# A change to a kernel

A Trainium2 kernel in raw Bass. Each change is traced through the code before it is run; then its result is given, and at the end why.

## The inputs

From the reference program:

~~~python
kernel_name = 'mk_cond_resid_d2_seqx_r2_8f828c'
~~~

The reference program's inputs, by name, type and shape:

~~~text
x: float32 [128, 128, 512]
cond_1024: float32 [128, 512]
mask_Bx1x1xS_ff0: float32 [128, 1, 1, 128]
L0_cond_c_attn_w: float32 [512, 1536]
L0_cond_c_attn_b: float32 [1536]
L0_cond_c_proj_w: float32 [512, 512]
L0_cond_c_proj_b: float32 [512]
L0_cond_uk_w: float32 [512, 512]
L0_cond_uk_b: float32 [512]
L0_cond_uv_w: float32 [512, 512]
L0_cond_uv_b: float32 [512]
L1_cond_weight: float32 [1, 512, 512, 1]
~~~

## The kernel

This version passes the check below. Parts that the changes do not touch are left out, as marked.

~~~python
from contextlib import ExitStack
import concourse.bass as bass
from concourse import mybir
ALU = mybir.AluOpType
ACT = mybir.ActivationFunctionType
F32 = mybir.dt.float32
F32R = mybir.dt.float32r
P = 128
NB = 128
PAIRS = NB // 2
E = 512
NC = E // P
HD = 32
HC = P // HD
H = E // HD
KEYS = P + 1
IMG = P
KPAD = KEYS + 1
MASK_OUT = -10000.0
LOWEST = -3.4e38
QSCALE = float(HD) ** -0.5
WSCALE = float(E) ** -0.5
EPS = 1e-8
class Pair:
    def __init__(self, k):
        self.k = k
    def at(self, d):
        return Pair(self.k + d)
    @property
    def slot(self):
        return self.k % 2
    def count(self, per, n):
        return self.k * per + n
    def dma(self, n=1):
        return (self.k // 2 + n) * 16
    def batch(self):
        return 2 * self.k
def build(nc, x, xt, condT_in, ysc_in, mask, wqkv, bqkv, wproj, bproj, ukT_in, uvT_in, uv_b, biases_in, l1T_in, out):
    x_v = x.rearrange("b s e -> s b e")
    out_v = out.rearrange("b s e -> s b e")
    vrow_dram = nc.dram_tensor("v_rows", [NB, E], F32, kind="Internal").ap()
    pblocks = [nc.dram_tensor(f"p_blocks{b}", [P, HC, H * HD], F32, kind="Internal").ap() for b in range(2)]
    with ExitStack() as ctx:
        def sb(name, shape, dt=F32):
            return ctx.enter_context(nc.sbuf_tensor(name, shape, dt))
        def sem(name):
            return ctx.enter_context(nc.semaphore(name))
# ... lines 48 to 60 left out
        dnorm = sb("dnorm", [P, NB, NC])
# ... lines 62 to 64 left out
        xb = sb("xb", [P, 2, 2, E])
# ... lines 66 to 71 left out
        S = [sb(f"S{b}", [P, H, KEYS]) for b in range(2)]
# ... lines 73 to 77 left out
        yx_hi = sb("yx_hi", [P, NC, 2, P], F32R)
        yx_lo = sb("yx_lo", [P, NC, 2, P], F32R)
# ... lines 80 to 90 left out
        att = ctx.enter_context(nc.psum_tensor("att", [P, 4, 512], F32))
        A = ctx.enter_context(nc.psum_tensor("A", [P, 2, 512], F32))
        B = ctx.enter_context(nc.psum_tensor("B", [P, 2, 512], F32))
        qbias, kbias, ukbias, uvbias = (biases[:, n, :] for n in range(4))
        def chunks_of(t):
            return t.rearrange("p (c n) -> p c n", c=NC)
# ... lines 97 to 114 left out
        ident_ready, mask_zero, k_zero = sem("ident_ready"), sem("mask_zero"), sem("k_zero")
# ... lines 116 to 124 left out
        stored = [sem(f"stored{n}") for n in range(2)]
# ... lines 126 to 129 left out
        khi_done, qhi_done, v_kept = sem("khi_done"), sem("qhi_done"), sem("v_kept")
        s_done, s_kept = sem("s_done"), sem("s_kept")
        causal_step, causal_ready = sem("causal_step"), sem("causal_ready")
        floor_done = sem("floor_done")
# ... lines 134 to 140 left out
        p_placed = [sem(f"p_placed{b}") for b in range(2)]
        turned = sem("turned")
        turned_act, turned_dve = sem("turned_act"), sem("turned_dve")
        av_done = sem("av_done")
        ahi_done, alo_done = sem("ahi_done"), sem("alo_done")
        proj_done = sem("proj_done")
        xb_done = sem("xb_done")
        x1_done = sem("x1_done")
        yx_done = sem("yx_done")
        yhi_done, ylo_done = sem("yhi_done"), sem("ylo_done")
        l1_done = sem("l1_done")
        out_done = sem("out_done")
        late = att[:, 2:4]
        y_hi, y_lo = k_hi[:, :, :, 0:P], k_lo[:, :, :, 0:P]
        def turned_bank(b, c):
            return att[:, 2 + c % 2, :]
        def turned_heads(b, c):
            return turned_bank(b, c).rearrange("p (h i q) -> p i h q", h=HC, i=HC), pT[b][:, :, HC * c:HC * c + HC, :]
        block = ctx.enter_context(nc.Block())
        def columns(unit, c):
            return unit[:, c // 2, 256 * (c % 2):256 * (c % 2) + 256]
        def run_pairs(step):
            for k in range(PAIRS):
                step(Pair(k), k > 0, k < PAIRS - 1)
        LAST = Pair(PAIRS - 1)
        ROUNDS = (range(0, 3), range(3, 6), range(6, 8))
        KIMG, VROW, VIMG, DN = range(4)
        BANKS = att[:, 0, :], A[:, 0, :], A[:, 1, :], att[:, 2, :]
        def chunked(u):
            return BANKS[u].rearrange("p (c n) -> p c n", c=NC)
        @block.sync
        def _(sp):
            def load_x(p):
                sp.dma_start(xin[:], x_v[:, bass.ds(p.batch(), 2), :]).then_inc(x_loaded, 16)
            def load_xt(p):
                sp.dma_start(xT[:].rearrange("p c b t -> p (c b t)"), xt[p.k]).then_inc(xt_loaded, 16)
            def load_mask(p):
                rows = mask[bass.ds(p.batch(), 2), 0, 0, :].partition_broadcast(P)
                sp.dma_start(maskb[:, p.slot, :, 0:P], rows).then_inc(mask_loaded[p.slot], 16)
            def load_vrow(p):
                rows = vrow_dram[bass.ds(p.batch(), 2), :].partition_broadcast(P)
                sp.dma_start(vrow[:], rows).then_inc(vrow_loaded, 16)
            w_v = wqkv.rearrange("(c p) n -> p c n", p=P)
            def load_w(m):
                for half in range(2):
                    n = slice(2 * half, 2 * half + 2)
                    sp.dma_start(w_stage[m][:, n, :], w_v[:, n, w_columns[m]]).then_inc(w_loaded[2 * m + half], 16)
# ... lines 188 to 209 left out
            def place_p(p, b):
                sp.wait_ge(blocks_done, p.count(2, b + 1))
                if p.k:
                    sp.wait_ge(p_placed[b], p.count(64, 0))
                sp.dma_start(pblocks[b], pB[b][:].rearrange("p j h q -> p j (h q)")).then_inc(p_sent[b], 16)
            def take_p(p, b):
                sp.wait_ge(p_sent[b], p.count(16, 16))
                if p.k:
                    sp.wait_ge(av_done, p.at(-1).count(2, b + 1))
                if p.k == 0:
                    sp.wait_ge(unit_done, DN + 1)
                for j in range(HC):
                    sp.dma_start(pT[b][HD * j:HD * j + HD].rearrange("a i h q -> a i (h q)"),
                                 pblocks[b][:, j, :].rearrange("(i a) f -> a i f", i=HC)).then_inc(p_placed[b], 16)
            def store(q):
                sp.wait_ge(out_done, q.count(2, 2))
                sp.dma_start(out_v[:, bass.ds(q.batch(), 2), :], xb[:, q.slot]).then_inc(stored[q.slot], 16)
            def step(p, back, ahead):
                if p.k > 1:
                    store(p.at(-2))
                if not ahead:
                    return
                if ahead:
                    if back:
                        sp.wait_ge(max_done, p.at(-1).count(2, 2))
                    load_mask(p.at(1))
                    sp.wait_ge(v_kept, p.count(2, 2))
                    load_vrow(p.at(1))
                if p.k + 2 < PAIRS:
                    sp.wait_ge(xlo_done, p.at(1).count(1, 1))
                    load_xt(p.at(2))
                place_p(p, 0)
                take_p(p, 0)
                place_p(p, 1)
                if ahead:
                    sp.wait_ge(xb_done, p.count(1, 1))
                    load_x(p.at(1))
                take_p(p, 1)
            run_pairs(step)
            store(LAST.at(-1))
            for a in range(2):
                cols = slice(2 * P * a, 2 * P * a + 2 * P)
                sp.wait_ge(out_done, LAST.count(2, a + 1))
                sp.dma_start(out_v[:, bass.ds(LAST.batch(), 2), cols],
                             xb[:, LAST.slot, :, cols]).then_inc(stored[LAST.slot], 16)
            for n in range(2):
                sp.wait_ge(stored[n], 16 * (PAIRS // 2 + (n == LAST.slot)))
        @block.gpsimd
        def _(pool):
            nc.gpsimd.memset(ident0[:], 0.0).then_inc(ident_ready, 1)
            pool.wait_ge(ident_ready, 1)
            nc.gpsimd.affine_select(out=ident[:], in_=ident0[:], compare_op=ALU.not_equal, fill=1.0, base=0,
                                    pattern=[[-1, P]], channel_multiplier=1).then_inc(ident_ready, 1)
            nc.gpsimd.memset(maskb[:, :, :, IMG:KEYS], 0.0).then_inc(mask_zero, 1)
            for t in (k_hi, k_lo):
                nc.gpsimd.memset(t[:, :, :, KEYS:KPAD].bitcast(F32), 0.0).then_inc(k_zero, 1)
            nc.gpsimd.memset(causal_scale[:], QSCALE).then_inc(causal_step, 1)
            nc.gpsimd.memset(causal_floor[:], 0.0).then_inc(causal_step, 1)
            pool.wait_ge(causal_step, 2)
# ... lines 269 to 272 left out
            def floor_mask(p):
                pool.wait_ge(mask_loaded[p.slot], p.dma())
                rows = maskb[:, p.slot, :, 0:P]
                nc.gpsimd.tensor_tensor(rows, rows, causal_floor[:].unsqueeze(1).to_broadcast([P, 2, P]),
                                        ALU.add).then_inc(floor_done, 1)
            def scale_y(q, b):
                pool.wait_ge(x1_done, q.count(2, b + 1))
                nc.gpsimd.tensor_tensor(
                    yx[:, :, b, :], xb[:, q.slot, b].rearrange("p (c l) -> p c l", c=NC),
                    ysc[:, q.batch() + b, :].unsqueeze(2).to_broadcast([P, NC, P]),
                    ALU.mult).then_inc(yx_done, 1)
            def keep_xT_lo(p):
                pool.wait_ge(xhi_done, p.count(1, 1))
                nc.gpsimd.tensor_tensor(xT_lo[:, p.slot], xT[:], xT_hi[:, p.slot].bitcast(F32),
                                        ALU.subtract).then_inc(xlo_done, 1)
            def normalize(p, b, chunks):
                pool.wait_ge(rz_done, p.count(2, b + 1))
                for c in chunks:
                    heads = slice(HC * c, HC * c + HC)
                    s = S[b][:, heads, 0:P]
                    nc.gpsimd.tensor_tensor(s, s, rz[:, b, heads].unsqueeze(2).to_broadcast([P, HC, P]),
                                            ALU.mult).then_inc(norm_done, 1)
            def add_bias(p):
                pool.wait_ge(x_loaded, p.count(16, 16))
                if p.k == 0:
                    pool.wait_ge(rows_loaded, 16 * 3)
                    pool.wait_ge(w_lo_done, 6)
                if p.k > 1:
                    pool.wait_ge(stored[p.slot], p.at(-2).dma())
                nc.gpsimd.tensor_tensor(xb[:, p.slot], xin[:],
                                        pbias[:].unsqueeze(1).to_broadcast([P, 2, E]), ALU.add).then_inc(xb_done, 1)
            keep_xT_lo(Pair(0))
            floor_mask(Pair(0))
            def square_weights():
                pool.wait_ge(ysc_loaded, 16)
                y_chunks = ysc[:].rearrange("p b c -> p c b")
                nc.gpsimd.tensor_tensor(ysq, y_chunks, y_chunks, ALU.mult).then_inc(wsq_done, 1)
                pool.wait_ge(l_loaded, 16)
                pool.wait_ge(unit_done, KIMG + 1)
                for c in range(NC):
                    nc.gpsimd.tensor_tensor(w_sq[:, c], l_stage[:, c], l_stage[:, c], ALU.mult).then_inc(wsq_done, 1)
            def refine_demod_root():
                pool.wait_ge(dn_step, 2)
                nc.gpsimd.tensor_tensor(dn_r, dn_t, dn_t, ALU.mult).then_inc(dn_newton, 1)
                pool.wait_ge(dn_newton, 1)
                nc.gpsimd.tensor_tensor(dn_r, dn_r, dn_u, ALU.mult).then_inc(dn_newton, 1)
                pool.wait_ge(dn_newton, 2)
                nc.gpsimd.tensor_scalar(dn_r, dn_r, -0.5 * WSCALE, 1.5 * WSCALE, ALU.mult, ALU.add)\
                    .then_inc(dn_newton, 1)
                pool.wait_ge(dn_newton, 3)
                nc.gpsimd.tensor_tensor(dnorm[:].rearrange("p b d -> p d b"), dn_t, dn_r,
                                        ALU.mult).then_inc(dn_newton, 1)
            square_weights()
            def step(p, back, ahead):
                if ahead:
                    keep_xT_lo(p.at(1))
                if p.k == 1:
                    refine_demod_root()
                normalize(p, 0, range(NC))
                if back:
                    scale_y(p.at(-1), 0)
                if ahead:
                    normalize(p, 1, range(0, 1))
                if back:
                    scale_y(p.at(-1), 1)
                normalize(p, 1, range(1 if ahead else 0, NC))
                if ahead:
                    floor_mask(p.at(1))
                add_bias(p)
            run_pairs(step)
            scale_y(LAST, 0)
            scale_y(LAST, 1)
        @block.scalar
        def _(act):
            def keep_xT_hi(p):
                act.wait_ge(xt_loaded, p.count(16, 16))
                if p.k > 1:
                    act.wait_ge(v_done, p.at(-2).count(2, 2))
                nc.scalar.activation(xT_hi[:, p.slot], xT[:], ACT.Copy).then_inc(xhi_done, 1)
            def keep_q_hi(p, half):
                act.wait_ge(q_done, p.count(2, half + 1))
                for c in range(2 * half, 2 * half + 2):
                    last = nc.scalar.activation(qc_hi[:, c, :], columns(B, c), ACT.Identity, bias=qbias[:, c:c + 1])
                last.then_inc(qhi_done, 1)
            def keep_k_hi(p):
                act.wait_ge(k_done, p.count(1, 1))
                for c in range(NC):
                    nc.scalar.activation(k_hi[:, c, :, 0:P],
                                         columns(A, c).rearrange("p (b t) -> p b t", b=2), ACT.Identity,
                                         bias=kbias[:, c:c + 1])
                nc.scalar.activation(k_hi[:, :, :, IMG].rearrange("p c b -> p b c"),
                                     kimgT[:, bass.ds(p.batch(), 2), :], ACT.Copy).then_inc(khi_done, 1)
            def exps(p, b, heads):
                if heads[0] == 0:
                    act.wait_ge(max_done, p.count(2, b + 1))
                for h in heads:
                    last = nc.scalar.activation(S[b][:, h, :], S[b][:, h, :], ACT.Exp, bias=nmax[:, b, h:h + 1],
                                                accum_out=zsum[:, b, h:h + 1])
                if h == H - 1:
                    last.then_inc(exp_done, 1)
            def keep_yx_hi(q, b, hi=yx_hi):
                act.wait_ge(yx_done, q.count(2, b + 1))
                nc.scalar.activation(hi[:, :, b], yx[:, :, b], ACT.Copy).then_inc(yhi_done, 1)
            def keep_image(u, dst, bias):
                act.wait_ge(unit_done, u + 1)
                for c in range(NC):
                    last = nc.scalar.activation(dst[:, :, c], chunked(u)[:, c, :], ACT.Identity,
                                                bias=bias[:, c:c + 1])
                last.then_inc(unit_kept, 1)
            def keep_w_hi(m):
                for half in range(2):
                    n = slice(2 * half, 2 * half + 2)
                    act.wait_ge(w_loaded[2 * m + half], 16)
                    nc.scalar.activation(w_hi[:, n, w_columns[m]], w_stage[m][:, n, :], ACT.Copy)\
                        .then_inc(w_hi_done, 1)
            def keep_wp_hi(half):
                n = slice(2 * half, 2 * half + 2)
                act.wait_ge(wp_loaded, 16)
                nc.scalar.activation(wp_hi[:, n, :], wp_stage[:, n, :], ACT.Copy).then_inc(wp_hi_done, 1)
            def keep_l_hi(half):
                n = slice(2 * half, 2 * half + 2)
                act.wait_ge(l_loaded, 16)
                nc.scalar.activation(l_hi[:, n], l_stage[:, n], ACT.Copy).then_inc(l_hi_done, 1)
# ... lines 396 to 401 left out
            act.wait_ge(unit_kept, 1)
            keep_k_hi(Pair(0))
            keep_wp_hi(0)
            keep_q_hi(Pair(0), 0)
            keep_wp_hi(1)
            keep_q_hi(Pair(0), 1)
            def step(p, back, ahead):
                if ahead:
                    keep_xT_hi(p.at(1))
                if not back:
                    keep_l_hi(0)
                    keep_l_hi(1)
                cuts = (12, H) if ahead else (6, 12)
                exps(p, 0, range(0, cuts[0]))
                if back:
                    keep_aT_hi(p.at(-1), 0)
                exps(p, 0, range(cuts[0], cuts[1]))
                if back:
                    keep_aT_hi(p.at(-1), 1)
                if not ahead:
                    exps(p, 0, range(cuts[1], H))
                if not back:
                    keep_image(VIMG, vimgT, uvbias)
                exps(p, 1, range(H))
                if not back:
                    act.wait_ge(dn_step, 1)
                    nc.scalar.activation(dn_r, dn_u, ACT.Sqrt).then_inc(dn_root, 1)
                if back:
                    keep_yx_hi(p.at(-1), 0)
                if ahead:
                    keep_k_hi(p.at(1))
                if back:
                    keep_yx_hi(p.at(-1), 1)
                if ahead:
                    keep_q_hi(p.at(1), 0)
                    keep_q_hi(p.at(1), 1)
            def keep_aT_hi(p, b):
                act.wait_ge(av_done, p.count(2, b + 1))
                for c in range(NC):
                    last = nc.scalar.activation(aT_hi[:, b, c, :], att[:, b, P * c:P * c + P], ACT.Identity,
                                                bias=vimgT[:, p.batch() + b, c:c + 1])
                last.then_inc(ahi_done, 1)
            def keep_turned(b, c):
                act.wait_ge(turned, NC * b + c + 1)
                src, dst = turned_heads(b, c)
                nc.scalar.activation(dst, src, ACT.Copy).then_inc(turned_act, 1)
            run_pairs(step)
            keep_turned(1, 0)
            keep_aT_hi(LAST, 0)
            keep_turned(1, 2)
            keep_aT_hi(LAST, 1)
            keep_yx_hi(LAST, 0, y_hi)
            keep_yx_hi(LAST, 1, y_hi)
        @block.vector
        def _(dve):
            def splits_low(out_ap, in_ap, hi_ap):
                return nc.vector.tensor_tensor(out_ap, in_ap, hi_ap.bitcast(F32), ALU.subtract)
            def keep_k_lo(p):
                dve.wait_ge(khi_done, p.count(1, 1))
                for c in range(NC):
                    nc.vector.scalar_tensor_tensor(
                        out=k_lo[:, c, :, 0:P], in0=columns(A, c).rearrange("p (b t) -> p b t", b=2),
                        scalar=kbias[:, c:c + 1], in1=k_hi[:, c, :, 0:P].bitcast(F32), op0=ALU.add, op1=ALU.subtract)
                nc.vector.tensor_tensor(
                    k_lo[:, :, :, IMG].rearrange("p c b -> p b c"),
                    kimgT[:, bass.ds(p.batch(), 2), :], k_hi[:, :, :, IMG].bitcast(F32).rearrange("p c b -> p b c"),
                    ALU.subtract).then_inc(klo_done, 1)
            def keep_q_lo(p, half):
                dve.wait_ge(qhi_done, p.count(2, half + 1))
                for c in range(2 * half, 2 * half + 2):
                    last = nc.vector.scalar_tensor_tensor(
                        out=qc_lo[:, c, :], in0=columns(B, c), scalar=qbias[:, c:c + 1],
                        in1=qc_hi[:, c, :].bitcast(F32), op0=ALU.add, op1=ALU.subtract)
                last.then_inc(qlo_done, 1)
            def keep_v(p, b):
                dve.wait_ge(vrow_loaded, p.count(16, 16))
                dve.wait_ge(v_done, p.count(2, b + 1))
                nc.vector.tensor_tensor(v[:, p.slot, b, :], B[:, b, :], vrow[:, b, :], ALU.add).then_inc(v_kept, 1)
            def keep_scores(p, r):
                units = ROUNDS[r]
                dve.wait_ge(s_done, p.count(3, r + 1))
                if p.k == 0:
                    dve.wait_ge(causal_ready, 2)
                for b in range(2):
                    kept = [n for n in units if n // NC == b]
# ... lines 487 to 491 left out
                    nc.vector.tensor_tensor(
                        S[b][:, heads, :].rearrange("p (c j) k -> p j c k", j=HC), scores[:, :, :, 0:KEYS],
                        causal_scale[:].unsqueeze(1).unsqueeze(1).to_broadcast([P, HC, len(kept), KEYS]),
                        ALU.mult).then_inc(s_kept, len(kept))
            def row_max(p, b, h0, h1):
                dve.wait_ge(floor_done, p.count(1, 1))
                dve.wait_ge(s_kept, p.count(8, NC * b + (h1 + HC - 1) // HC))
                for h in range(h0, h1):
                    last = nc.vector.tensor_tensor_reduce(
                        out=S[b][:, h, :], in0=S[b][:, h, :], in1=maskb[:, p.slot, b, :], scale=1.0, scalar=LOWEST,
                        op0=ALU.add, op1=ALU.max, accum_out=pmax[:, b, h:h + 1])
                if h1 < H:
                    return
                last.then_inc(rowmax_done, 1)
                dve.wait_ge(rowmax_done, p.count(2, b + 1))
                nc.vector.tensor_scalar(nmax[:, b, :], pmax[:, b, :], -1.0, None, ALU.mult).then_inc(max_done, 1)
            def invert_sum(p, b):
                dve.wait_ge(exp_done, p.count(2, b + 1))
                nc.vector.reciprocal(rz[:, b, :], zsum[:, b, :]).then_inc(rz_done, 1)
            def transpose_blocks(p, b):
                dve.wait_ge(norm_done, p.count(8, 4 * b + 4))
                if p.k:
                    dve.wait_ge(p_sent[b], p.count(16, 0))
                nc.vector.transpose(pB[b][:].rearrange("p j h q -> p h j q"), S[b][:, :, 0:P]).then_inc(blocks_done, 1)
            def first_residual(q, b):
                if b == 0:
                    dve.wait_ge(xb_done, q.count(1, 1))
                dve.wait_ge(proj_done, q.count(2, b + 1))
                nc.vector.tensor_tensor(xb[:, q.slot, b], B[:, b, :], xb[:, q.slot, b], ALU.add).then_inc(x1_done, 1)
            def keep_yx_lo(q, b, hi=yx_hi, lo=yx_lo):
                dve.wait_ge(yhi_done, q.count(2, b + 1))
                splits_low(lo[:, :, b], yx[:, :, b], hi[:, :, b]).then_inc(ylo_done, 1)
            def keep_turned(b, c):
                dve.wait_ge(turned, NC * b + c + 1)
                src, dst = turned_heads(b, c)
                nc.vector.tensor_copy(dst, src).then_inc(turned_dve, 1)
            def demodulate(q, unit):
                for a in range(2):
                    dve.wait_ge(l1_done, q.count(2, a + 1))
                    for d in range(2 * a, 2 * a + 2):
                        for b in range(2):
                            x1 = xb[:, q.slot, b, P * d:P * d + P]
                            last = nc.vector.scalar_tensor_tensor(
                                out=x1, in0=columns(unit, d)[:, P * b:P * b + P],
                                scalar=dnorm[:, q.batch() + b, d:d + 1], in1=x1, op0=ALU.mult, op1=ALU.add)
                    last.then_inc(out_done, 1)
            def keep_aT_lo(p, b):
                dve.wait_ge(ahi_done, p.count(2, b + 1))
                for c in range(NC):
                    last = nc.vector.scalar_tensor_tensor(
                        out=aT_lo[:, b, c, :], in0=att[:, b, P * c:P * c + P],
                        scalar=vimgT[:, p.batch() + b, c:c + 1], in1=aT_hi[:, b, c, :].bitcast(F32),
                        op0=ALU.add, op1=ALU.subtract)
                last.then_inc(alo_done, 1)
            def keep_w_lo(m):
                for half in range(2):
                    n = slice(2 * half, 2 * half + 2)
                    dve.wait_ge(w_hi_done, 2 * m + half + 1)
                    splits_low(w_lo[:, n, w_columns[m]], w_stage[m][:, n, :],
                               w_hi[:, n, w_columns[m]]).then_inc(w_lo_done, 1)
            def keep_wp_lo(half):
                n = slice(2 * half, 2 * half + 2)
                dve.wait_ge(wp_hi_done, half + 1)
                splits_low(wp_lo[:, n, :], wp_stage[:, n, :], wp_hi[:, n, :]).then_inc(wp_lo_done, 1)
            def keep_l_lo(half):
                n = slice(2 * half, 2 * half + 2)
                dve.wait_ge(l_hi_done, half + 1)
                splits_low(l_lo[:, n], l_stage[:, n], l_hi[:, n]).then_inc(l_lo_done, 1)
            def make_vrow():
                dve.wait_ge(unit_done, VROW + 1)
                dve.wait_ge(vrow_ready, 1)
                nc.vector.tensor_tensor(vrow_st, vb_bc, BANKS[VROW], ALU.subtract).then_inc(vrow_ready, 1)
            keep_w_lo(0)
            keep_w_lo(1)
# ... lines 566 to 570 left out
            keep_q_lo(Pair(0), 1)
            dve.wait_ge(rows_loaded, 16 * 3)
            nc.vector.tensor_tensor(vb_bc, vb_bc, uvb_bc, ALU.subtract).then_inc(vrow_ready, 1)
            def take_demod_sum():
                dve.wait_ge(unit_done, DN + 1)
                nc.vector.tensor_scalar(dn_u, chunked(DN), WSCALE * WSCALE, EPS, ALU.mult, ALU.add)\
                    .then_inc(dn_step, 1)
            def invert_demod_root():
                dve.wait_ge(dn_root, 1)
                nc.vector.reciprocal(dn_t, dn_r).then_inc(dn_step, 1)
            def first_step(p):
                keep_scores(p, 0)
# ... lines 583 to 592 left out
                keep_v(p, 1)
                dve.wait_ge(wsq_done, 1 + NC)
                transpose_blocks(p, 0)
                take_demod_sum()
# ... lines 597 to 602 left out
            def step(p, back, ahead):
                if not back:
                    return first_step(p)
                keep_scores(p, 0)
                row_max(p, 0, 0, 6)
                keep_scores(p, 1)
                row_max(p, 0, 6, H)
                keep_scores(p, 2)
                row_max(p, 1, 0, H)
                if not ahead:
                    return last_step(p)
                keep_v(p, 0)
                if back:
                    keep_aT_lo(p.at(-1), 0)
                invert_sum(p, 0)
                if back:
                    keep_v(p, 1)
                    keep_aT_lo(p.at(-1), 1)
                    first_residual(p.at(-1), 0)
                transpose_blocks(p, 0)
                if back:
                    first_residual(p.at(-1), 1)
                invert_sum(p, 1)
                if back:
                    keep_yx_lo(p.at(-1), 0)
                if ahead:
                    keep_k_lo(p.at(1))
                if back:
                    keep_yx_lo(p.at(-1), 1)
                if ahead:
                    keep_q_lo(p.at(1), 0)
                    keep_q_lo(p.at(1), 1)
                transpose_blocks(p, 1)
                if p.k == 1:
                    dve.wait_ge(dn_newton, 4)
                demodulate(p.at(-1), A)
            def last_step(p):
                keep_v(p, 0)
                keep_aT_lo(p.at(-1), 0)
                keep_v(p, 1)
                invert_sum(p, 0)
                keep_aT_lo(p.at(-1), 1)
                first_residual(p.at(-1), 0)
                first_residual(p.at(-1), 1)
                keep_turned(0, 0)
                keep_turned(0, 1)
                invert_sum(p, 1)
                keep_turned(0, 2)
                keep_turned(0, 3)
                keep_turned(1, 1)
                keep_aT_lo(p, 0)
                keep_turned(1, 3)
                keep_yx_lo(p.at(-1), 0)
                keep_yx_lo(p.at(-1), 1)
                keep_aT_lo(p, 1)
                first_residual(p, 0)
                first_residual(p, 1)
                keep_yx_lo(p, 0, y_hi, y_lo)
                keep_yx_lo(p, 1, y_hi, y_lo)
                demodulate(p.at(-1), A)
                demodulate(p, late)
            run_pairs(step)
        @block.tensor
        def _(pe):
            def transpose(out_ap, in_ap):
                return nc.tensor.transpose(out_ap, in_ap, ident[:])
            def three_products(out_ap, lhs_rhs_pairs):
                n = len(lhs_rhs_pairs)
                for i, ((l_h, l_l), (r_h, r_l)) in enumerate(lhs_rhs_pairs):
                    nc.tensor.matmul(out_ap, l_h, r_h, start=(i == 0), stop=False)
                    nc.tensor.matmul(out_ap, l_h, r_l, start=False, stop=False)
                    last = nc.tensor.matmul(out_ap, l_l, r_h, start=False, stop=(i == n - 1))
                return last
            def x_moving(p, n):
                return tuple(t[:, p.slot, n].rearrange("p b t -> p (b t)") for t in (xT_hi, xT_lo))
            def project_k(p, half):
                pe.wait_ge(xlo_done, p.count(1, 1))
                if p.k > 0:
                    pe.wait_ge(klo_done, p.at(-1).count(1, 1))
                if p.k > 2:
                    pe.wait_ge(out_done, p.at(-3).count(2, 2))
                for c in range(2 * half, 2 * half + 2):
                    w = slice(E + P * c, E + P * c + P)
                    last = three_products(columns(A, c), [((w_hi[:, n, w], w_lo[:, n, w]), x_moving(p, n))
                                                          for n in range(NC)])
                if half:
                    last.then_inc(k_done, 1)
            def project_q(p, back):
                for c in range(NC):
                    if p.k > 1 and c % 2 == 0:
                        pe.wait_ge(x1_done, p.at(-2).count(2, c // 2 + 1))
                    w = slice(P * c, P * c + P)
                    last = three_products(columns(B, c), [((w_hi[:, n, w], w_lo[:, n, w]), x_moving(p, n))
                                                          for n in range(NC)])
                    if c % 2:
                        last.then_inc(q_done, 1)
            def project_v(p):
                for b in range(2):
                    pe.wait_ge(qlo_done, p.count(2, b + 1))
                    for n in range(NC):
                        x_h, x_l, w_h, w_l = xT_hi[:, p.slot, n, b, :], xT_lo[:, p.slot, n, b, :], w_hi[:, n, 2 * E:], w_lo[:, n, 2 * E:]
                        for m, (left, right) in enumerate(((x_h, w_h), (x_h, w_l), (x_l, w_h))):
                            last = nc.tensor.matmul(B[:, b, :], left, right, start=(n == m == 0),
                                                    stop=(n == NC - 1 and m == 2))
                            if n == NC - 1 and m == 2:
                                last.then_inc(v_done, 1)
                            yield
            def scores_and_v(p, back):
                v_steps = project_v(p)
                pe.wait_ge(qlo_done, p.count(2, 2))
                pe.wait_ge(klo_done, p.count(1, 1))
                if not back:
                    pe.wait_ge(k_zero, 2)
                if p.k > 1:
                    pe.wait_ge(alo_done, p.at(-2).count(2, 2))
                for r, units in enumerate(ROUNDS):
                    if r:
                        pe.wait_ge(s_kept, p.count(8, units[0]))
                    for n in units:
                        b, c, at = n // NC, n % NC, n - units[0]
                        to = slice(KPAD * at, KPAD * at + KPAD)
                        for m, (q, k) in enumerate(((q_hi, k_hi), (q_hi, k_lo), (q_lo, k_hi))):
                            for j in range(HC):
                                rows = slice(HD * j, HD * j + HD)
                                last = nc.tensor.matmul(att[:, j, to], q[rows, c, b, :], k[rows, c, b, :],
                                                        start=(m == 0), stop=(m == 2))
                    last.then_inc(s_done, 1)
                    for _ in range(8):
                        next(v_steps, None)
            def attend(p, b):
                if p.k == LAST.k:
                    pe.wait_ge(turned_dve, NC + 2 * b)
                    if b:
                        pe.wait_ge(turned_act, 2)
                else:
                    pe.wait_ge(p_placed[b], p.count(64, 64))
                for h in range(H):
                    c, j = h // HC, h % HC
                    last = nc.tensor.matmul(att[HD * j:HD * j + HD, b, P * c:P * c + P],
                                            v[:, p.slot, b, HD * h:HD * h + HD], pT[b][:, :, h, :],
                                            start=True, stop=True)
                last.then_inc(av_done, 1)
            def project_out(q, b):
                pe.wait_ge(alo_done, q.count(2, b + 1))
                last = three_products(B[:, b, :], [((aT_hi[:, b, n, :], aT_lo[:, b, n, :]),
                                                    (wp_hi[:, n, :], wp_lo[:, n, :])) for n in range(NC)])
                last.then_inc(proj_done, 1)
            def modulated(q, unit, hi=yx_hi, lo=yx_lo):
                pe.wait_ge(ylo_done, q.count(2, 2))
                for d in range(NC):
                    last = three_products(columns(unit, d), [
                        ((l_hi[:, c, d, :], l_lo[:, c, d, :]),
                         (hi[:, c], lo[:, c])) for c in range(NC)])
                    if d % 2:
                        last.then_inc(l1_done, 1)
            def image(u, uT):
                for o in range(NC):
                    for n in range(NC):
                        last = nc.tensor.matmul(chunked(u)[:, o, :], uT[:, n, P * o:P * o + P],
                                                condT[:, n, :], start=(n == 0), stop=(n == NC - 1))
                last.then_inc(unit_done, 1)
            pe.wait_ge(cond_loaded, 16)
            pe.wait_ge(uk_loaded, 16)
            image(KIMG, ukT)
            pe.wait_ge(w_lo_done, 2)
            for half in range(2):
# ... lines 769 to 772 left out
            def image_values():
                pe.wait_ge(uv_loaded, 16)
                for n in range(NC):
                    last = nc.tensor.matmul(BANKS[VROW], condT[:, n, :], uvT[:, n, :], start=(n == 0), stop=(n == NC - 1))
                last.then_inc(unit_done, 1)
                image(VIMG, uvT)
            def demod_sums(p):
                pe.wait_ge(s_kept, p.count(8, 8))
                pe.wait_ge(wsq_done, 1 + NC)
                for d in range(NC):
                    for c in range(NC):
                        last = nc.tensor.matmul(chunked(DN)[:, d, :], w_sq[:, c, d, :], ysq[:, c, :],
                                                start=(c == 0), stop=(c == NC - 1))
                last.then_inc(unit_done, 1)
            def step(p, back, ahead):
                scores_and_v(p, back)
                if not back:
                    image_values()
                    demod_sums(p)
                    pe.wait_ge(vrow_ready, 2)
                    pe.wait_ge(unit_kept, 2)
                if ahead:
                    project_k(p.at(1), 0)
                pe.wait_ge(s_kept, p.count(8, 8))
                if back:
                    for b in range(2):
                        attend(p.at(-1), b)
                if ahead:
                    project_k(p.at(1), 1)
                if p.k == 1:
                    pe.wait_ge(wp_lo_done, 2)
                    pe.wait_ge(l_lo_done, 2)
                for b in range(2):
                    pe.wait_ge(v_kept, p.count(2, b + 1))
                    if back:
                        project_out(p.at(-1), b)
                if ahead:
                    project_q(p.at(1), back)
                    pe.wait_ge(klo_done, p.at(1).count(1, 1))
                if not back:
                    pe.wait_ge(dn_step, 1)
                if back and ahead:
                    modulated(p.at(-1), A)
            def turn_p(p, b):
                for c in range(NC):
                    pe.wait_ge(norm_done, p.count(8, NC * b + c + 1))
                    if b and c == 2:
                        pe.wait_ge(turned_act, 1)
                    elif b or c >= 2:
                        pe.wait_ge(turned_dve, NC + 1 if b and c == 3 else NC * b + c - 1)
                    for j in range(HC):
                        last = transpose(turned_bank(b, c)[:, P * j:P * j + P], S[b][:, HC * c + j, 0:P])
                    last.then_inc(turned, 1)
            run_pairs(step)
            pe.wait_ge(ident_ready, 2)
            turn_p(LAST, 0)
            pe.wait_ge(alo_done, LAST.at(-1).count(2, 2))
            attend(LAST, 0)
            turn_p(LAST, 1)
            attend(LAST, 1)
            pe.wait_ge(x1_done, LAST.at(-1).count(2, 2))
            for b in range(2):
                project_out(LAST, b)
            modulated(LAST.at(-1), A)
            modulated(LAST, late, y_hi, y_lo)
def _laid_out(inputs):
    import numpy as _np
    def chunks(w):
        return w.reshape(NC, P, -1).transpose(1, 0, 2)
    x, cond = inputs['x'], inputs['cond_1024']
    bqkv, uv_b = inputs['L0_cond_c_attn_b'], inputs['L0_cond_uv_b']
    arrays = dict(
        x=x, xt=x.reshape(PAIRS, 2, P, NC, P).transpose(0, 4, 3, 1, 2).reshape(PAIRS, P, NC * 2 * P),
        condT=chunks(cond.T), ysc=cond.reshape(NB, P, NC).transpose(1, 0, 2),
        mask=inputs['mask_Bx1x1xS_ff0'], wqkv=inputs['L0_cond_c_attn_w'], bqkv=bqkv,
        wproj=inputs['L0_cond_c_proj_w'], bproj=inputs['L0_cond_c_proj_b'],
        ukT=chunks(inputs['L0_cond_uk_w'].T), uvT=chunks(inputs['L0_cond_uv_w'].T), uv_b=uv_b,
        biases=_np.concatenate([b.reshape(NC, P).T for b in (bqkv[0:E], bqkv[E:2 * E], inputs['L0_cond_uk_b'], uv_b)],
                               axis=1),
        l1T=inputs['L1_cond_weight'].reshape(P, NC, P, NC).transpose(2, 3, 1, 0))
    return {name: _np.ascontiguousarray(a) for name, a in arrays.items()}
def kernel(**inputs):
    import numpy as _np
# ... lines 856 to 860 left out
    for name, a in _laid_out({n: _np.asarray(a) for n, a in inputs.items()}).items():
        arrays[f"in_{name}"] = a
        args.append(nc.dram_tensor(f"in_{name}", a.shape, _mybir.dt.from_np(a.dtype), kind="ExternalInput").ap())
    args.append(nc.dram_tensor("out_0", (NB, P, E), _mybir.dt.float32, kind="ExternalOutput").ap())
# ... lines 865 to 868 left out
~~~

## The check

Each version is built for the chip and then run in the instruction-level simulator with its race detector on. The run must end, and the outputs must be finite and agree with the reference within bounds. A version can fail by a data race, a semaphore race, a deadlock, NaN or inf, wrong values, a read of memory that it has not written, or a refusal by the build. The simulator fills memory that was never written with NaN and refuses most reads of bytes that still belong to an earlier tile.

## Change 1, to the kernel above

~~~diff
--- before.py
+++ after.py
@@ -247,13 +247,12 @@
                 take_p(p, 1)
             run_pairs(step)
             store(LAST.at(-1))
-            for a in range(2):
-                cols = slice(2 * P * a, 2 * P * a + 2 * P)
-                sp.wait_ge(out_done, LAST.count(2, a + 1))
+            for n, cols in ((2, slice(0, 2 * P)), (3, slice(2 * P, 3 * P)), (4, slice(3 * P, E))):
+                sp.wait_ge(out_done, LAST.count(2, n))
                 sp.dma_start(out_v[:, bass.ds(LAST.batch(), 2), cols],
                              xb[:, LAST.slot, :, cols]).then_inc(stored[LAST.slot], 16)
             for n in range(2):
-                sp.wait_ge(stored[n], 16 * (PAIRS // 2 + (n == LAST.slot)))
+                sp.wait_ge(stored[n], 16 * (PAIRS // 2 + 2 * (n == LAST.slot)))
         @block.gpsimd
         def _(pool):
             nc.gpsimd.memset(ident0[:], 0.0).then_inc(ident_ready, 1)
@@ -333,9 +332,11 @@
                     scale_y(p.at(-1), 0)
                 if ahead:
                     normalize(p, 1, range(0, 1))
-                if back:
+                if back and ahead:
                     scale_y(p.at(-1), 1)
                 normalize(p, 1, range(1 if ahead else 0, NC))
+                if not ahead:
+                    scale_y(p.at(-1), 1)
                 if ahead:
                     floor_mask(p.at(1))
                 add_bias(p)
@@ -411,15 +412,14 @@
                 if not back:
                     keep_l_hi(0)
                     keep_l_hi(1)
-                cuts = (12, H) if ahead else (6, 12)
-                exps(p, 0, range(0, cuts[0]))
+                if not ahead:
+                    return last_step(p)
+                exps(p, 0, range(0, 12))
                 if back:
                     keep_aT_hi(p.at(-1), 0)
-                exps(p, 0, range(cuts[0], cuts[1]))
+                exps(p, 0, range(12, H))
                 if back:
                     keep_aT_hi(p.at(-1), 1)
-                if not ahead:
-                    exps(p, 0, range(cuts[1], H))
                 if not back:
                     keep_image(VIMG, vimgT, uvbias)
                 exps(p, 1, range(H))
@@ -445,13 +445,22 @@
                 act.wait_ge(turned, NC * b + c + 1)
                 src, dst = turned_heads(b, c)
                 nc.scalar.activation(dst, src, ACT.Copy).then_inc(turned_act, 1)
+            def last_step(p):
+                exps(p, 0, range(0, 6))
+                keep_aT_hi(p.at(-1), 0)
+                exps(p, 0, range(6, H))
+                exps(p, 1, range(0, 3))
+                keep_aT_hi(p.at(-1), 1)
+                exps(p, 1, range(3, H))
+                keep_yx_hi(p.at(-1), 0)
+                keep_turned(1, 0)
+                keep_aT_hi(p, 0)
+                keep_turned(1, 2)
+                keep_yx_hi(p.at(-1), 1)
+                keep_aT_hi(p, 1)
+                keep_yx_hi(p, 0, y_hi)
+                keep_yx_hi(p, 1, y_hi)
             run_pairs(step)
-            keep_turned(1, 0)
-            keep_aT_hi(LAST, 0)
-            keep_turned(1, 2)
-            keep_aT_hi(LAST, 1)
-            keep_yx_hi(LAST, 0, y_hi)
-            keep_yx_hi(LAST, 1, y_hi)
         @block.vector
         def _(dve):
             def splits_low(out_ap, in_ap, hi_ap):
@@ -525,16 +534,19 @@
                 dve.wait_ge(turned, NC * b + c + 1)
                 src, dst = turned_heads(b, c)
                 nc.vector.tensor_copy(dst, src).then_inc(turned_dve, 1)
-            def demodulate(q, unit):
-                for a in range(2):
-                    dve.wait_ge(l1_done, q.count(2, a + 1))
-                    for d in range(2 * a, 2 * a + 2):
-                        for b in range(2):
-                            x1 = xb[:, q.slot, b, P * d:P * d + P]
-                            last = nc.vector.scalar_tensor_tensor(
-                                out=x1, in0=columns(unit, d)[:, P * b:P * b + P],
-                                scalar=dnorm[:, q.batch() + b, d:d + 1], in1=x1, op0=ALU.mult, op1=ALU.add)
-                    last.then_inc(out_done, 1)
+            def demodulate(q, unit, halves=range(2), each=False):
+                for d in [2 * a + i for a in halves for i in range(2)]:
+                    if each:
+                        dve.wait_ge(l1_done, q.count(2, d + 1))
+                    elif d % 2 == 0:
+                        dve.wait_ge(l1_done, q.count(2, d // 2 + 1))
+                    for b in range(2):
+                        x1 = xb[:, q.slot, b, P * d:P * d + P]
+                        last = nc.vector.scalar_tensor_tensor(
+                            out=x1, in0=columns(unit, d)[:, P * b:P * b + P],
+                            scalar=dnorm[:, q.batch() + b, d:d + 1], in1=x1, op0=ALU.mult, op1=ALU.add)
+                    if each or d % 2:
+                        last.then_inc(out_done, 1)
             def keep_aT_lo(p, b):
                 dve.wait_ge(ahi_done, p.count(2, b + 1))
                 for c in range(NC):
@@ -635,32 +647,36 @@
                 transpose_blocks(p, 1)
                 if p.k == 1:
                     dve.wait_ge(dn_newton, 4)
-                demodulate(p.at(-1), A)
+                if p.at(1).k < LAST.k:
+                    demodulate(p.at(-1), A)
             def last_step(p):
                 keep_v(p, 0)
                 keep_aT_lo(p.at(-1), 0)
                 keep_v(p, 1)
+                demodulate(p.at(-2), A, range(0, 1))
                 invert_sum(p, 0)
+                demodulate(p.at(-2), A, range(1, 2))
                 keep_aT_lo(p.at(-1), 1)
                 first_residual(p.at(-1), 0)
-                first_residual(p.at(-1), 1)
                 keep_turned(0, 0)
                 keep_turned(0, 1)
                 invert_sum(p, 1)
                 keep_turned(0, 2)
                 keep_turned(0, 3)
+                first_residual(p.at(-1), 1)
                 keep_turned(1, 1)
                 keep_aT_lo(p, 0)
                 keep_turned(1, 3)
                 keep_yx_lo(p.at(-1), 0)
                 keep_yx_lo(p.at(-1), 1)
+                first_residual(p, 0)
                 keep_aT_lo(p, 1)
-                first_residual(p, 0)
+                keep_yx_lo(p, 0, y_hi, y_lo)
+                demodulate(p.at(-1), A, range(0, 1))
                 first_residual(p, 1)
-                keep_yx_lo(p, 0, y_hi, y_lo)
                 keep_yx_lo(p, 1, y_hi, y_lo)
-                demodulate(p.at(-1), A)
-                demodulate(p, late)
+                demodulate(p.at(-1), A, range(1, 2))
+                demodulate(p, late, each=True)
             run_pairs(step)
         @block.tensor
         def _(pe):
@@ -747,13 +763,13 @@
                 last = three_products(B[:, b, :], [((aT_hi[:, b, n, :], aT_lo[:, b, n, :]),
                                                     (wp_hi[:, n, :], wp_lo[:, n, :])) for n in range(NC)])
                 last.then_inc(proj_done, 1)
-            def modulated(q, unit, hi=yx_hi, lo=yx_lo):
+            def modulated(q, unit, hi=yx_hi, lo=yx_lo, chunks=range(NC)):
                 pe.wait_ge(ylo_done, q.count(2, 2))
-                for d in range(NC):
+                for d in chunks:
                     last = three_products(columns(unit, d), [
                         ((l_hi[:, c, d, :], l_lo[:, c, d, :]),
                          (hi[:, c], lo[:, c])) for c in range(NC)])
-                    if d % 2:
+                    if d % 2 or q.k == LAST.k:
                         last.then_inc(l1_done, 1)
             def image(u, uT):
                 for o in range(NC):
@@ -786,6 +802,8 @@
                 last.then_inc(unit_done, 1)
             def step(p, back, ahead):
                 scores_and_v(p, back)
+                if not ahead:
+                    return last_step(p)
                 if not back:
                     image_values()
                     demod_sums(p)
@@ -811,7 +829,7 @@
                     pe.wait_ge(klo_done, p.at(1).count(1, 1))
                 if not back:
                     pe.wait_ge(dn_step, 1)
-                if back and ahead:
+                if back and p.at(1).k < LAST.k:
                     modulated(p.at(-1), A)
             def turn_p(p, b):
                 for c in range(NC):
@@ -823,18 +841,27 @@
                     for j in range(HC):
                         last = transpose(turned_bank(b, c)[:, P * j:P * j + P], S[b][:, HC * c + j, 0:P])
                     last.then_inc(turned, 1)
+            def last_step(p):
+                before = p.at(-1)
+                pe.wait_ge(s_kept, p.count(8, 8))
+                attend(before, 0)
+                modulated(p.at(-2), A)
+                attend(before, 1)
+                pe.wait_ge(v_kept, p.count(2, 2))
+                project_out(before, 0)
+                turn_p(p, 0)
+                project_out(before, 1)
+                attend(p, 0)
+                turn_p(p, 1)
+                pe.wait_ge(x1_done, before.count(2, 2))
+                project_out(p, 0)
+                attend(p, 1)
+                pe.wait_ge(out_done, p.at(-2).count(2, 2))
+                modulated(before, A, chunks=range(0, 2))
+                project_out(p, 1)
+                modulated(before, A, chunks=range(2, NC))
+                modulated(p, late, y_hi, y_lo)
             run_pairs(step)
-            pe.wait_ge(ident_ready, 2)
-            turn_p(LAST, 0)
-            pe.wait_ge(alo_done, LAST.at(-1).count(2, 2))
-            attend(LAST, 0)
-            turn_p(LAST, 1)
-            attend(LAST, 1)
-            pe.wait_ge(x1_done, LAST.at(-1).count(2, 2))
-            for b in range(2):
-                project_out(LAST, b)
-            modulated(LAST.at(-1), A)
-            modulated(LAST, late, y_hi, y_lo)
 def _laid_out(inputs):
     import numpy as _np
     def chunks(w):
~~~

### Trace

1. The diff, hunk by hunk.
 - sync: the last store becomes three DMAs, waiting `out_done` at `LAST.count(2, n)` for n = 2, 3, 4. The final wait on `stored[1]` grows.
 - gpsimd: on the last step, `scale_y(p.at(-1), 1)` moves behind `normalize(p, 1, ...)`.
 - scalar: a `last_step` reorders exps, aT, turned and yx. It touches `att`, `S`, `yx_hi` and `k_hi` (as `y_hi`).
 - vector: `demodulate` gains `halves` and `each`. The demodulation of pair 61 moves from step 62 to step 63, and `last_step` is reordered.
 - tensor: `modulated` gains `chunks` and increments `l1_done` per chunk for LAST. `modulated(61)` moves into `last_step`, which interleaves attend, project_out, turn_p and modulated over `att`, `A` and `B`. The wait on `ident_ready` goes.

2. Store counts. LAST.k = 63, slot 1. Odd pairs 1 to 61 give 31 DMAs on `stored[1]`. LAST gives three, so 34*16, and the wait is 16 * (32 + 2). `stored[0]` gets 32. `out_done` reaches 126 after pair 62, and LAST adds four with `each=True`. The waits 128, 129 and 130 cover d = 0 and 1, then d = 2, then d = 3, which matches the column slices. These counts agree.

3. Pair 61 moving. DVE step 62 tests `p.at(1).k < LAST.k`, 63 < 63, false. Step 61 still does pair 60. PE skips pair 61 at step 62 likewise. Does project_k(63) in step 62 need it? It waits on `out_done` for pair 60 (122), given by DVE step 61. `modulated(61, A)` writes A at step 63 after `scores_and_v` waited `klo_done` 64, so DVE is done with K in A, and ACT before it through `khi_done`. Is `yx_hi` safe from keep_yx_hi(62, 0)? That follows `yx_done` 125, `x1_done` 125 and `proj_done` 125, and project_out(62, 0) sits behind modulated(61) on PE, whose matmuls complete in program order. Ordered.

4. xb slot 1. add_bias(63) waits `stored[1]` at 31*16 = 496. store(61) waits `out_done` 124, which the two half calls of demodulate(61) give. Could this cycle? demodulate(61) needs only `l1_done` 123 and 124, from modulated(61), which waits `ylo_done` 124 from DVE step 62. No cycle.

5. Last step, PE against DVE. attend(62, 0) waits on `p_placed[0]`, then comes modulated(61), then attend(62, 1). `v_kept` 128 needs DVE keep_aT_lo(62, 0) first, which needs `ahi_done` 125. ACT gives that after six exps and `av_done` 125, already given. project_out(62, 0) waits `alo_done` 125. DVE then passes first_residual(62, 0) on `proj_done` 125. turn_p(63, 0) needs `norm_done`, from rz of invert_sum(63, 0), earlier on DVE. Its c = 2 and 3 need `turned_dve` 1 and 2, which DVE gives next. project_out(62, 1) waits `alo_done` 126, given before keep_turned(0, 0). No wait here closes on itself.

6. Second part. attend(63, 0) waits `turned_dve` 4. Its bank 0 was released by `alo_done` 125, and bank 1 by 126. In turn_p(63, 1), c = 0 needs 3, c = 1 needs 4, c = 2 needs `turned_act` 1, and c = 3 needs `turned_dve` 5. ACT reaches keep_turned(1, 0) after keep_yx_hi(62, 0), `yx_done` 125, given before Pool's normalize(63, 1). DVE's fifth is keep_turned(1, 1), behind first_residual(62, 1), whose `proj_done` 126 precedes attend(63, 0) on PE. attend(63, 1) needs 6 and `turned_act` 2. keep_turned(1, 3) and keep_turned(1, 2) supply them, with `turned` at 8 and 7. Pool's moved scale_y(62, 1) waits `x1_done` 126, available. The chain finishes.

7. The removed `pe.wait_ge(ident_ready, 2)`. The first read of `ident` follows a wait on `norm_done` near 505, incremented by a much later Pool instruction. The Trainium skill's GPSIMD reference warns that consecutive Pool instructions do not synchronise the cores with each other, but each core takes them in order and completion needs all eight. A later completed instruction therefore implies the affine_select. Ordered.

8. B and A at the end. project_out(63, 0) follows `x1_done` 126, so both B banks are free. modulated(62, A) follows `out_done` 124, so demodulate(61) has left A. Chunks 0 and 1 are A bank 0, because `columns` gives `unit[:, c // 2, ...]`. The increment at d = 1 releases bank 0 while chunks 2 and 3 write bank 1. Different banks.

9. The late unit. `late = att[:, 2:4]`. Its earlier readers, the keep_turned copies, are covered by the waits of attend(63, 1). Then `if d % 2 or q.k == LAST.k: last.then_inc(l1_done, 1)` runs for d = 0, 1, 2, 3, with values 127 to 130. DVE with `each` waits `l1_done` 126 + d + 1.
 - d = 0: PE writes `att[:, 2, 0:256]` and raises 127.
 - PE goes straight on to d = 1, `att[:, 2, 256:512]`, with 12 matmuls and no wait on DVE.
 - DVE sees 127 and reads `columns(late, 0)`, which is bank 2, columns 0:128 and 128:256, all 128 partitions.
 Does anything order these two? The only wait in `modulated` is `ylo_done` 128, at the top. `out_done` is not awaited there. So a DVE read and PE writes touch one 2 KiB bank in the same quadrants with no ordering. d = 2 and d = 3 repeat it in bank 3.

10. Is overlap real or only formal? DVE's preceding work is demodulate(62, A, range(1, 2)), released at 126, four operations of 128 columns each. PE meanwhile spends 12 matmuls of 256 columns on d = 0 and 12 more on d = 1, so DVE is likely to read inside the d = 1 window. The Trainium skill's PSUM page states that a TensorE write and a VectorE read in one bank and quadrant collide even at disjoint columns, and asks for guarding by bank. The old version incremented only at odd d, after the whole bank was written.

11. Weighing. The semaphore counts, the wait graph and the buffer reuse all close. `first_step`, part of `keep_scores` and part of `kernel` are not printed and do not bear on this. What remains is the unordered access to banks 2 and 3 of `att` between `modulated(p, late, ...)` and `demodulate(p, late, each=True)`. The forecast is a reported PSUM bank conflict at the tail of the last pair.

Verdict before the run: it fails with a data race (chance of passing: 6 in 100).

### Result

The version failed with a data race.

~~~text
PsumBankConflict: PSUM bank conflict (core 0): DVE READ(att) and the earlier PE WRITE(att) both use PSUM bank 2, partitions 0-31, and nothing orders them: the earlier instruction is PE instruction #20540 and engine DVE is only synchronized with PE instructions through #20528.
Prior Instruction I-36275 :  PE Matmult out=[dt.float32@att_set+1280:[[2048, 128], [1, 256]]] in=[dt.float32r@k_hi_set+780:[[1040, 128], [130, 2], [1, 128]], dt.float32r@l_lo_set+1664:[[2048, 128], [1, 128]]] start_tensor_calc=False stop_tensor_calc=True tile_size=(128, 128) tile_position=(0, 0)  update:S[l1_done]++1
Current Instruction I-14171 : DVE TensorScalarPtr wait:S[l1_done]>=127 out=[dt.float32@xb_set+1024:[[2048, 128], [1, 128]]] in=[dt.float32@att_set+1024:[[2048, 128], [1, 128]], dt.float32@dnorm_set+504:[[512, 128], [1, 1]], dt.float32@xb_set+1024:[[2048, 128], [1, 128]]] op0=AluOpType.mult reverse0=False op1=AluOpType.add reverse1=False apply_transpose=False is_tensor_scalar_addr=False is_scalar_tensor_tensor=True is_tensor_tensor_scan=False negate_second_output=False 
~~~

## Trying a fix

Step 9 found it: PE instruction #20540, writing att_set+1280, is the d = 1 chunk in bank 2, while DVE, released by l1_done>=127, reads chunk d = 0 at att_set+1024. Bank 3 repeats it. Giving each LAST chunk its own att bank keeps the per-chunk increments.

~~~diff
--- before.py
+++ after.py
@@ -151,5 +151,5 @@
         l1_done = sem("l1_done")
         out_done = sem("out_done")
-        late = att[:, 2:4]
+        late = att
         y_hi, y_lo = k_hi[:, :, :, 0:P], k_lo[:, :, :, 0:P]
         def turned_bank(b, c):
@@ -159,4 +159,6 @@
         block = ctx.enter_context(nc.Block())
         def columns(unit, c):
+            if unit is late:
+                return att[:, c, 0:256]
             return unit[:, c // 2, 256 * (c % 2):256 * (c % 2) + 256]
         def run_pairs(step):
~~~

PE now writes chunks 0 to 3 in banks 0 to 3, so DVE reads a finished bank. The new risk is reusing banks 0 and 1: project_out(63, 1) waits alo_done 128, after both aT readers. Banks 2 and 3 are released by attend(63, 1) through turned_dve 6 and turned_act 2. Counts and PSUM size stay. A left-out use of late or a later hidden fault is the remaining doubt, and it is small. Chance of passing: 92 in 100.

The patched version passed the check.

The pass confirms that one bank per chunk leaves no unordered access to `att` at the tail, as far as the simulator checks; the patched version was not run on a chip. The patch cures the fault. It adds no wait and keeps the per-chunk increments and the three stores. The late unit now spans four half-used banks. The halves of `A` are already signalled a bank at a time and need no mending.

## Why change 1 failed

The deciding rule is in the Trainium skill's PSUM page: a TensorE write and a VectorE read in one bank and quadrant collide even on disjoint columns, so the guard must be by bank and quadrant, not by address. Formerly `l1_done` rose only at odd `d`, with the whole bank written, and that protected these reads.

A chip would be harmed if the accesses overlap in time: that page reports error 1004 and wrong data for colliding readers. Overlap is likely here, but not run.

The trace in hindsight. The trace's forecast was right. Step 9 decided it, and the message confirms its values and its bank. Step 10's overlap in time was a likelihood; the message shows only missing order.

The recounts agree: 34*16 on `stored[1]`, 496 for `add_bias(63)`, 505 for the first `norm_done` wait of `turn_p(LAST, 0)`, `turned_dve` 6 with `turned_act` 2, and `out_done` 128, 129 and 130.

No deciding step rested on left-out lines. The patched version leaves the orders of steps 2 to 8 as they were and passes, which settles the doubts about deadlock, the removed `ident_ready` wait and the reuse of `A`, as far as the simulator checks them.

To carry over. When a change signals a PSUM result in smaller pieces, map each piece to its bank, and check that every write that the producer makes after an increment either lands in another bank or quadrant than the piece being read, or is ordered after the reader.
